# A change to a kernel

A Trainium2 kernel in raw Bass. Each change is traced through the code before it is run; then its result is given, and at the end why.

## The inputs

From the reference program:

~~~python
kernel_name = 'mk_xattn_ffn_d1_seqx_r4_282c24'
~~~

The reference program's inputs, by name, type and shape:

~~~text
x: float32 [32, 256, 256]
ctx_1024: float32 [32, 120, 256]
L0_xattn_Wq: float32 [256, 256]
L0_xattn_Wk: float32 [256, 256]
L0_xattn_Wv: float32 [256, 256]
L0_xattn_Wp: float32 [256, 256]
L0_xattn_bp: float32 [256]
L0_ffn_norm_weight: float32 [256]
L0_ffn_router_weight: float32 [16, 256]
L0_ffn_router_bias: float32 [16]
L0_ffn_fc1_weight: float32 [16, 1024, 256]
L0_ffn_fc1_bias: float32 [16, 1024]
L0_ffn_fc2_weight: float32 [16, 256, 1024]
L0_ffn_fc2_bias: float32 [16, 256]
~~~

## The kernel

This version passes the check below. Parts that the changes do not touch are left out, as marked.

~~~python
import concourse.bass as bass
from concourse import mybir
from contextlib import ExitStack
FP32 = mybir.dt.float32
FP32R = mybir.dt.float32r
BF16 = mybir.dt.bfloat16
FP16 = mybir.dt.float16
I32 = mybir.dt.int32
U32 = mybir.dt.uint32
ALU = mybir.AluOpType
ACT = mybir.ActivationFunctionType
AX = mybir.AxisListType
P = 128
B, S, D = 32, 256, 256
M = 120
H, DH = 16, 16
KD = D // P
TB = S // P
N = B * S
NT = N // P
E = 16
F = 1024
KF = F // P
CAP = N // E
NC = 8
CT = N // NC
TC = NT // NC
GT = CAP // P
# ... lines 29 to 39 left out
FE = 2
def attention_phase(nc, ctx, sem, bank, ident, L, search_consts, x, ctxT, wq, wk, wv, wp, bp, nw, rw, rb, out, xn_table):
    def sb(name, shape, dt):
        return ctx.enter_context(nc.sbuf_tensor(name, shape, dt))
# ... lines 44 to 94 left out
    pool_const, dve_const, search_const = sem("pool_const"), sem("dve_const"), sem("search_const")
# ... lines 96 to 117 left out
    def known(b):
        return isinstance(b, int)
    def batch(i, c, off):
        b, j = 2 * i + c - off, i + (c - off) // 2
        return b, (c - off) % 2, j, not known(b) or 0 <= b < B
    def run(eng, step, first, last):
        lo = last + 2 + (last + 2) % 2
        hi = (B + first) // 2 * 2
# ... lines 126 to 130 left out
        for s in range(hi, B + last):
# ... lines 132 to 134 left out
    def _(sp):
        def load_x(b, u):
            sp.dma_start(X[u][:, :, :], x[bass.ds(b, 1), :, :].rearrange("o (t p) d -> p (o t) d", p=P)) \
                .then_inc(x_loaded[u], 16)
        def load_ctx(b, u):
            sp.dma_start(CTX[u][:, :, :], ctxT[bass.ds(b, 1), :, :].rearrange("o (k p) m -> p (o k) m", p=P)) \
# ... lines 141 to 143 left out
        for t, w, loaded in ((wk_sb, wk, wk_loaded), (wq_sb, wq, w_loaded), (wv_sb, wv, w_loaded), (wp_sb, wp, w_loaded)):
            sp.dma_start(t[:, :, :], w.rearrange("(k p) c -> p k c", p=P)).then_inc(loaded, 16)
        sp.dma_start(bp_sb[:, :], bp.rearrange("(o d) -> o d", o=1).to_broadcast([P, D])).then_inc(w_loaded, 16)
        load_x(1, 1)
        load_ctx(1, 1)
        sp.dma_start(nw_sb[:, :], nw).then_inc(w_loaded, 16)
        sp.dma_start(rw_sb[:, :, :], rw.rearrange("(k p) e -> p k e", p=P)).then_inc(w_loaded, 16)
        sp.dma_start(rb_sb[:, :], rb.rearrange("(o d) -> o d", o=1).to_broadcast([P, E])).then_inc(w_loaded, 16)
        sp.wait_ge(pool_const, NCONST)
        sp.wait_ge(dve_const, 6)
        for u in range(2):
            sp.dma_start(KX[u][MAX_ROW:P:HP, :, :, :, :].bitcast(FP32).rearrange("p n f e m -> p (n f e m)"), ones[:, :]) \
                .then_inc(ones_moved, 16)
        def hold(s, value):
            wait(sp, s, value)
            if not known(value):
                sp.sem_inc(sp_passed, 1)
        def step(i, c):
            def attended():
                b, u, j, live = batch(i, c, 0)
                if live:
# ... lines 165 to 167 left out
                    sp.dma_start(OC[:, :, :].rearrange("p g q -> p (g q)"), PVS[0:P:2, :, :]).then_inc(oc_moved, 16)
            def row_sums():
                b, u, j, live = batch(i, c, 0)
                if live:
# ... lines 172 to 174 left out
                    sp.dma_start(RC[:, :, :].rearrange("p g q -> p (g q)"), PVS[1:P:2, :, :]).then_inc(rc_moved, 16)
            def maxima():
                b, u, j, live = batch(i, c, -1)
                if live:
                    hold(nmT_ready, b + 1)
                    sp.dma_start(QX[u][MAX_ROW:P:HP, :, :].bitcast(FP32), NMT[:, :].bitcast(FP32)).then_inc(max_moved[u], 16)
            def clear_maxima():
                b, u, j, live = batch(i, c, -2)
                if live:
                    hold(score_done, HN * (b - 1))
                    if known(b) and b < 2:
                        hold(dve_const, 6)
                    sp.dma_start(QX[u][MAX_ROW:P:HP, :, :].bitcast(FP32), no_max[:, :]).then_inc(qx_moved[u], 16)
            def queries(term, part, ready):
                b, u, j, live = batch(i, c, -2)
                if live:
                    hold(ready, b + 1)
                    hold(score_done, HN * (b - 1))
                    sp.dma_start(QX[u][term:P:4, :, :].bitcast(FP32).rearrange("p (n e) q -> p n (e q)", e=HE),
                                 part[:, :, :].bitcast(FP32).rearrange("p e q -> p (e q)")).then_inc(qx_moved[u], 16)
            def keys(term, part, ready):
                b, u, j, live = batch(i, c, -2)
                if live:
                    hold(ready, b + 1)
                    hold(score_done, HN * (b - 1))
                    sp.dma_start(KX[u][term:P:4, :, :, :, :].bitcast(FP32).rearrange("p n f e m -> p n (f e m)"),
                                 part[:, :, :, :].bitcast(FP32).rearrange("p f e m -> p (f e m)")).then_inc(kx_moved[u], 16)
            def rows():
                b, u, j, live = batch(i, c, -3)
                if live and not (known(b) and b < 2):
# ... lines 205 to 207 left out
            def context():
                b, u, j, live = batch(i, c, -3)
                if live and not (known(b) and b < 2):
# ... lines 211 to 213 left out
            def store_x1():
                b, u, j, live = batch(i, c, 2)
                if live:
                    hold(x1_ready, b + 1)
                    sp.dma_start(out[bass.ds(b, 1), :, :].rearrange("o (t p) d -> p (o t) d", p=P),
                                 X1[u][:, :, :]).then_inc(x1_stored[u], 16)
            def store_xn2():
                b, u, j, live = batch(i, c, 4)
                if live:
                    hold(xn2_ready, b + 1)
                    sp.dma_start(xn_table.rearrange("(p t) d -> p t d", t=NT)[:, bass.ds(TB * b, TB), :],
# ... lines 225 to 234 left out
            rows()
# ... lines 236 to 239 left out
        run(sp, step, -3, 4)
        for u in range(2):
            sp.wait_ge(x1_stored[u], 16 * (B // 2))
            sp.wait_ge(xn2_stored[u], 16 * (B // 2))
    @block.gpsimd
    def _(pool):
# ... lines 246 to 255 left out
        def step(i, c):
# ... lines 257 to 264 left out
            def normalise(src, mv, rstd, dst, ready):
                pool.sem_inc(pool_passed, 1)
                for t in range(TB):
                    ins = pool.tensor_scalar(dst[:, t, :], src[:, t, :], mv[:, t, 0:1], rstd[:, t:t + 1],
# ... lines 269 to 283 left out
            def rows2():
                b, u, j, live = batch(i, c, 2)
                if live:
                    wait(pool, xn2T_done, b - 1)
                    wait(pool, xn2_stored[u], 16 * j)
                    pool.wait_ge(rstd2_ready, b + 1)
                    normalise(X1[u], mv2[u], rstd2[u], XN2[u], xn2_ready)
            def residual():
                b, u, j, live = batch(i, c, -1)
                if live:
                    if known(b) and b == 0:
                        pool.wait_ge(w_loaded, 16 * 7)
                    wait(pool, x1_ready, b - 1)
                    pool.tensor_tensor(XB[u][:, :, :], X[u][:, :, :],
                                       bp_sb[:, :].rearrange("p (o d) -> p o d", o=1).to_broadcast([P, TB, D]),
                                       ALU.add).then_inc(xb_ready, 1)
            deviations(-2, mv1, ve1, rstd1, 1.0, EPS, stats1_ready, ve1_ready, rstd1_ready)
            rows1()
# ... lines 302 to 310 stand in the diff
        act.activation(warm[:, :], minus_half[:, 0:1], ACT.Exp)
        def step(i, c):
            def exp(k):
                b, u, j, live = batch(i, c, 0)
                if live:
                    act.wait_ge(score_done, HN * b + k // 2 + 1)
                    wait(act, pv_done, HN * (b - 2) + k // 2 + 1)
                    act.activation(PT[u][0:M, HE * k:HE * (k + 1), :], score_bank[k % 2][0:M, :], ACT.Exp, scale=SCALE) \
                        .then_inc(exp_ready, 1)
            def keep_pv(half, ready):
                b, u, j, live = batch(i, c, 0)
                if live:
                    act.wait_ge(pv_done, HN * b + 2 * (half + 1))
                    wait(act, oc_moved, 16 * b)
                    wait(act, rc_moved, 16 * b)
                    act.activation(PVS[:, half, :], pv_bank[half][:, :], ACT.Copy).then_inc(ready, 1)
            def rows():
                b, u, j, live = batch(i, c, -2)
# ... lines 329 to 354 left out
            def keys():
                b, u, j, live = batch(i, c, -2)
                if live:
# ... lines 358 to 361 left out
                    if known(b) and b == 0:
# ... lines 363 to 366 left out
            def rows2():
                b, u, j, live = batch(i, c, 3)
                if live:
                    act.wait_ge(xn2T_done, b + 1)
                    wait(act, logit_done, b - 1)
                    if known(b) and b == 0:
# ... lines 373 to 387 left out
            rows2()
            keep_pv(1, pvs1_ready)
            rows()
# ... lines 391 to 394 left out
    def _(dve):
# ... lines 396 to 400 left out
        def step(i, c):
# ... lines 402 to 425 left out
            def rows():
# ... lines 427 to 480 left out
            rows()
# ... lines 482 to 484 left out
    def _(pe):
        pe.wait_ge(pool_const, 2)
        pe.wait_ge(wk_loaded, 16)
        def step(i, c):
            def transpose_rows(dst, src, done):
                for k in range(KD):
                    for t in range(TB):
                        ins = pe.transpose(dst[:, k * S + t * P:k * S + (t + 1) * P], src[:, t, k * P:(k + 1) * P],
                                           ident[:, :])
                ins.then_inc(done, 1)
            def keys():
                b, u, j, live = batch(i, c, -3)
                if live:
                    pe.wait_ge(ctx_loaded[u], 16 * (j + 1))
                    if known(b) and b < 3:
# ... lines 500 to 507 left out
            def rows():
                b, u, j, live = batch(i, c, -2)
                if live:
                    pe.wait_ge(xn_ready, b + 1)
                    if known(b) and b < 2:
                        wait(pe, xnT_ready, b)
                    elif known(b) and b < 6:
# ... lines 515 to 518 left out
            def queries():
                b, u, j, live = batch(i, c, -2)
                if live:
                    if known(b) and b == 0:
                        pe.wait_ge(w_loaded, 16 * 7)
                    pe.wait_ge(xnT_ready, b + 1)
                    if known(b) and b < 5:
# ... lines 526 to 533 left out
            def values():
                b, u, j, live = batch(i, c, -2)
                if live:
                    pe.wait_ge(ctx_loaded[u], 16 * (j + 1))
                    if known(b) and b < 2:
                        wait(pe, va_ready, b)
                    elif known(b) and b == 2:
# ... lines 541 to 546 left out
            def max_scores(q):
                b, u, j, live = batch(i, c, -1)
                if live:
                    t, n = q // HN, q % HN
                    if q == 0:
                        if known(b) and b == 0:
# ... lines 553 to 560 left out
            def maxima():
                b, u, j, live = batch(i, c, -1)
                if live:
                    pe.wait_ge(max_ready, NQ * (b + 1))
                    if known(b) and b + 1 >= B:
# ... lines 566 to 583 left out
            def weigh(k, off):
                b, u, j, live = batch(i, c, off)
                if live:
                    if k == 0:
                        if known(b) and b + 1 >= B:
# ... lines 589 to 592 left out
                    if k == 2:
                        if known(b) and b + 2 >= B:
# ... lines 595 to 603 left out
            def project():
                b, u, j, live = batch(i, c, 1)
                if live:
                    pe.wait_ge(oT_ready, b + 1)
                    if known(b) and b + 1 >= B:
# ... lines 609 to 616 left out
            def rows2():
                b, u, j, live = batch(i, c, 3)
                if live:
                    pe.wait_ge(xn2_ready, b + 1)
                    if known(b) and b + 4 >= B:
                        pe.wait_ge(ql_ready, B)
# ... lines 623 to 626 left out
            def router_logits():
                b, u, j, live = batch(i, c, 3)
                if live:
                    pe.wait_ge(xn2T_ready, b + 1)
                    if known(b) and b + 4 >= B:
                        pe.wait_ge(nmT_ready, B)
# ... lines 633 to 640 left out
            rows2()
# ... lines 642 to 651 left out
            rows()
# ... lines 653 to 665 left out
def search_constants(pool, consts, same_e, same_e_below, same_e16, zero_row):
    pool.memset(same_e[:, :], 0.0).then_inc(consts, 1)
    pool.memset(zero_row[:, :], 0.0).then_inc(consts, 1)
    n = 2
    for k in range(-(NC - 1), NC):
        pool.wait_ge(consts, n)
        pool.affine_select(out=same_e[:, :], in_=same_e[:, :], compare_op=ALU.not_equal, fill=1.0, base=k * E,
                           pattern=[[-1, P]], channel_multiplier=1).then_inc(consts, 1)
        n += 1
    pool.wait_ge(consts, n)
    pool.affine_select(out=same_e_below[:, :], in_=same_e[:, :], compare_op=ALU.is_gt, fill=0.0, base=0,
                       pattern=[[1, P]], channel_multiplier=-1).then_inc(consts, 1)
    pool.tensor_copy(same_e16[:, :], same_e[:, :]).then_inc(consts, 1)
def sum_experts(eng, tree, src, ready):
    for k, dst in enumerate(tree):
# ... lines 681 to 683 left out
        eng.tensor_tensor(dst[:, :, :], src[:, :, 0:w], src[:, :, w:2 * w], ALU.add).then_inc(ready, 1)
        src = dst
def routed_phase(nc, ctx, sem, bank, ident, L, search_consts, slot_table, first_ranks, xn_table, w1T, b1, w2T, b2, nw, out):
    def sb(name, shape, dt):
        return ctx.enter_context(nc.sbuf_tensor(name, shape, dt))
    def pair(name, shape, dt):
        return [sb(f"{name}{u}", shape, dt) for u in range(2)]
    same_e, same_e_below, same_e16, zero_row = search_consts
    probs = sb("probs", [P, NT, E], FP32)
    W1, W2 = sb("W1", [P, KD, F], FP32), sb("W2", [P, KF, D], FP32)
# ... lines 694 to 696 left out
    XG = pair("XG", [P, GT, D], FP32)
# ... lines 698 to 700 left out
    ones16 = sb("ones16", [P, P], FP16)
    spread = sb("spread", [P, E, NC, TC], FP16)
# ... lines 703 to 705 left out
    row_f, row_of = sb("row_f", [P, E, GT], FP32), sb("row_of", [P, E + 2, GT], I32)
    rows2 = sb("rows2", [P, 2, GT, 2 * P], FP32)
    RI = pair("RI", [P, GT], I32)
    FR, first_place = pair("FR", [P, GT, P], FP32), pair("first_place", [P, GT], FP32)
    before = sb("before", [P, GT, P], FP16)
# ... lines 711 to 717 left out
    B2 = pair("B2", [P, D], FP32)
    II, IO = pair("II", [P, GT], I32), pair("IO", [P, GT], I32)
    GK = pair("GK", [P, GT], FP32)
    XTH, XTL = pair("XTH", [P, KD, CAP], FP32R), pair("XTL", [P, KD, CAP], FP32R)
    hf4 = sb("hf4", [P, 4, CAP], FP32)
    HH, HL = pair("HH", [P, KF, CAP], FP32R), pair("HL", [P, KF, CAP], FP32R)
    Y0 = sb("Y0", [P, GT, D], FP32)
    C = pair("C", [P, GT, D], FP32)
    ranked2 = sb("ranked2", [P, 2, CT], FP32)
    cand, missed, both = (sb(n, [P, 1], U32) for n in ("cand", "missed", "both"))
    bit = [sb(f"bit{u}", [P, 1], U32) for u in range(2)]
    missed_i, cand_i = (sb(n, [P, 1], I32) for n in ("missed_i", "cand_i"))
    count16 = sb("count16", [P, 1], FP16)
    counts = sb("counts", [P, 2], FP32)
    need = sb("need", [P, 8], FP32)
    warm_gelu = sb("warm_gelu", [P, 1], FP32)
    HF = [hf4[:, n, :] for n in range(4)]
    RK = [rows2[:, u, :, :] for u in range(2)]
# ... lines 736 to 742 stand in the diff
    junk = hf4[:, 2:4, :].rearrange("p n s -> p (n s)")
    LP = junk.rearrange("p (j q) -> p j q", j=TC)
    eq = Y0[:, :, :].rearrange("p g d -> p (g d)")
    gt = picked2[:, :, :, :].rearrange("p u r q -> p (u r q)")
    eq_count, gt_count = (C[u][:, :, :].rearrange("p g d -> p (g d)") for u in range(2))
    taken, gates = eq_count.rearrange("p (t e) -> p t e", e=E), gt_count.rearrange("p (j q) -> p j q", j=TC)
    expl = rows2[:, 0, :, :].rearrange("p r w -> p (r w)").rearrange("p (t e) -> p t e", e=E)
    tree_at = rows2[:, 1, :, :].rearrange("p r w -> p (r w)")
    tree, start = [], 0
    for k in range(4):
        w = NT * (E >> (k + 1))
        tree.append(tree_at[:, start:start + w].rearrange("p (t e) -> p t e", t=NT))
        start += w
    xt_bank = bank[0:2]
    h_bank = bank[2:6]
    y_bank = bank[6:8]
    last_bank = [bank[0], bank[1], bank[6], bank[7]]
    logits_t, cnt_bank, first_ends_bank = bank[0:2], bank[2], bank[3]
    ends_bank, taken_bank, gates_bank = bank[4:6], bank[6:8], bank[6:8]
    lp_ready, lt_done = sem("lp_ready"), sem("lt_done")
    step_dve, bit_ready = sem("step_dve"), sem("bit_ready")
    count_ready, total_done = sem("count_ready"), sem("total_done")
# ... lines 765 to 771 stand in the diff
    gathered = [sem(f"gathered{u}") for u in range(2)]
    first_ranked = [sem(f"first_ranked{u}") for u in range(2)]
    first_gated = [sem(f"first_gated{u}") for u in range(2)]
    ranked = [sem(f"ranked{u}") for u in range(2)]
    rank_consts, spread_ready, ends_done, ends_ready = (sem(n) for n in ("rank_consts", "spread_ready", "ends_done", "ends_ready"))
    below_ready, tile_ready, row_ready = sem("below_ready"), sem("tile_ready"), sem("row_ready")
    ri_ready, place_ready, idx_ready = sem("ri_ready"), sem("place_ready"), sem("idx_ready")
    gate_picked, gate_found = sem("gate_picked"), sem("gate_found")
    taken_done, gate_step, gates_ready = sem("taken_done"), sem("gate_step"), sem("gates_ready")
    gates_t_done, table_ready = sem("gates_t_done"), sem("table_ready")
    xt_done, xth_ready, xt_ready = sem("xt_done"), sem("xth_ready"), sem("xt_ready")
    h_done, hf_ready, hh_ready, hl_ready = sem("h_done"), sem("hf_ready"), sem("hh_ready"), sem("hl_ready")
    y_done, y0_ready, c_ready = sem("y_done"), sem("y0_ready"), sem("c_ready")
    added, gk_ready = sem("added"), sem("gk_ready")
    last_done, last_ready, last_c = sem("last_done"), sem("last_ready"), sem("last_c")
    pool_passed, dve_passed = sem("pool_passed_e"), sem("dve_passed_e")
    block = ctx.enter_context(nc.Block())
    @block.sync
    def _(sp):
        def load_1(e):
            sp.wait_ge(w1l_ready, 2 * e)
            sp.dma_start(W1[:, :, :], w1T[bass.ds(e, 1), :, :].rearrange("o (k p) f -> p (o k) f", p=P)) \
                .then_inc(w1_loaded, 16)
        def load_2(e):
            sp.wait_ge(w2l_ready, e)
            sp.dma_start(W2[:, :, :], w2T[bass.ds(e, 1), :, :].rearrange("o (k p) d -> p (o k) d", p=P)) \
                .then_inc(w2_loaded, 16)
        def load_b(e, u, first=False):
            if not first:
                sp.wait_ge(y0_ready, e)
            sp.dma_start(B2[u][:, :], b2[bass.ds(e, 1), :].to_broadcast([P, D])).then_inc(b2_loaded[u], 16)
        sp.dma_start(W1[:, :, :], w1T[0:1, :, :].rearrange("o (k p) f -> p (o k) f", p=P)).then_inc(w1_loaded, 16)
        sp.dma_start(W2[:, :, :], w2T[0:1, :, :].rearrange("o (k p) d -> p (o k) d", p=P)).then_inc(w2_loaded, 16)
        sp.dma_start(NW[:, :], nw).then_inc(c_loaded, 16)
        sp.dma_start(B1[:, :], b1).then_inc(c_loaded, 16)
        load_b(0, 0, True)
# ... lines 808 to 821 stand in the diff
        load_2(3)
        load_b(3, 1)
        with sp.Fori(2, E // 2) as i:
            for u in range(2):
                load_1(2 * i + u)
                load_2(2 * i + u)
# ... lines 828 to 835 stand in the diff
            e = 2 * i + u
            pool.wait_ge(ri_ready, e - 1)
            pool.sem_inc(pool_passed, 1)
            lookup(RK[u], slot_table, RI[u], ranked[u])
        def gather(i, u):
            e = 2 * i + u
            pool.wait_ge(idx_ready, e + 1)
            pool.wait_ge(xt_done, e - 1)
            pool.sem_inc(pool_passed, 1)
            lookup(XG[u], xn_table, II[u], gathered[u])
        def add_up(i, u, first):
            e = 2 * i + u
            pool.wait_ge(c_ready, e + 1)
            if not first:
                pool.wait_ge(added, 16 * GT * e)
            pool.sem_inc(pool_passed, 1)
            for g in range(GT):
                pool.indirect_dma_start(out=out, in_=C[u][:, g, :], in_offset=None, compute_op=ALU.add,
# ... lines 854 to 858 left out
                  allow_small_or_imprecise_dtypes=True).then_inc(rank_consts, 1)
        pool.iota(p_row[:, :], pattern=[[1, P]], base=0, channel_multiplier=0,
                  allow_small_or_imprecise_dtypes=True).then_inc(rank_consts, 1)
        pool.memset(row_of[:, E:E + 2, :], 0).then_inc(rank_consts, 1)
        pool.memset(ones16[:, :], 1.0).then_inc(rank_consts, 1)
        pool.wait_ge(mx_ready, 1)
        pool.tensor_tensor(expl, L[:, :, :], mx[:, :, :].to_broadcast([P, NT, E]), ALU.subtract).then_inc(lx_ready, 1)
        pool.wait_ge(ex_ready, 1)
        sum_experts(pool, tree, expl, sum_ready)
        pool.wait_ge(w1h_ready, 2)
        pool.tensor_tensor(W1L[:, :, :], W1[:, :, :], W1H[:, :, :].bitcast(FP32), ALU.subtract).then_inc(w1l_ready, 2)
        pool.wait_ge(w2h_ready, 1)
        pool.tensor_tensor(W2L[:, :, :], W2[:, :, :], W2H[:, :, :].bitcast(FP32), ALU.subtract).then_inc(w2l_ready, 1)
        pool.wait_ge(w1h_ready, 4)
        for k in range(KD):
            pool.tensor_tensor(W1_1[:, 1, k, :, :], W1[:, k, :].rearrange("p (f c) -> p f c", c=P),
                               W1_1[:, 0, k, :, :].bitcast(FP32), ALU.subtract).then_inc(w1l_ready, 1)
        pool.wait_ge(rsm_ready, 1)
# ... lines 877 to 893 stand in the diff
        add_up(0, 0, True)
        gather(2, 0)
        ranks(3, 0)
        add_up(0, 1, False)
        gather(2, 1)
        with pool.Fori(2, E // 2 - 2) as i:
            ranks(i + 1, 1)
            add_up(i - 1, 0, False)
            gather(i + 1, 0)
            ranks(i + 2, 0)
            add_up(i - 1, 1, False)
            gather(i + 1, 1)
        ranks(E // 2 - 1, 1)
        add_up(E // 2 - 3, 0, False)
        gather(E // 2 - 1, 0)
        add_up(E // 2 - 3, 1, False)
        gather(E // 2 - 1, 1)
        add_up(E // 2 - 2, 0, False)
        add_up(E // 2 - 2, 1, False)
        add_up(E // 2 - 1, 0, False)
        for g in range(GT):
            pool.wait_ge(last_c, g + 1)
            if g == 0:
                pool.wait_ge(added, 16 * GT * (E - 1))
            pool.indirect_dma_start(out=out, in_=C[1][:, g, :], in_offset=None, compute_op=ALU.add,
                                    out_offset=bass.IndirectOffsetOnAxis(ap=IO[1][:, g:g + 1], axis=0)).then_inc(added, 16)
        pool.wait_ge(added, 16 * GT * E)
    @block.vector
    def _(dve):
        n = [0]
        def then(ins):
            n[0] += 1
            ins.then_inc(step_dve, 1)
            dve.wait_ge(step_dve, n[0])
        def decide(turn, r):
            m = 3 * ROUNDS * turn + (base + 3 * r)
            dve.tensor_scalar(junk, LT, cand[:, :].bitcast(FP32), None, ALU.is_ge, ALU.add,
                              accum_out=count16[:, :]).then_inc(count_ready, 1)
# ... lines 932 to 943 stand in the diff
        dve.tensor_reduce(mx[:, :, 0], L[:, :, :], axis=AX.X, op=ALU.max).then_inc(mx_ready, 1)
        dve.wait_ge(lt_done, 1)
        for j in range(2):
            ins = dve.tensor_copy(LT[:, 512 * j:512 * (j + 1)], logits_t[j][:, :])
        then(ins)
        dve.tensor_scalar(junk, LT, 0.0, None, ALU.is_ge, ALU.add, accum_out=count16[:, :]).then_inc(count_ready, 1)
        dve.memset(bit[0][:, :], 1 << 30).then_inc(bit_ready, 1)
        dve.wait_ge(total_done, 1)
        then(dve.tensor_scalar(missed_i[:, :], cnt_bank[:, 0:1], GMAX, None, ALU.is_lt))
        then(dve.tensor_scalar(cand_i[:, :], missed_i[:, :], 31, 31, ALU.logical_shift_left, ALU.arith_shift_right))
        dve.wait_ge(bit_ready, 1)
        then(dve.tensor_scalar(cand[:, :], cand_i[:, :].bitcast(U32), bit[0][:, :], None, ALU.bitwise_xor))
        base = n[0]
        for r in range(31 % ROUNDS):
            decide(0, r)
        with dve.Fori(0, 31 // ROUNDS) as turn:
            for r in range(31 % ROUNDS, 31 % ROUNDS + ROUNDS):
                decide(turn, r)
# ... lines 962 to 964 left out
        thr = cand[:, :].bitcast(FP32)
        dve.tensor_scalar(gt, LT, thr, None, ALU.is_gt, ALU.add, accum_out=counts[:, 0:1]).then_inc(step_dve, 1)
        dve.tensor_scalar(eq, LT, thr, None, ALU.is_equal, ALU.add, accum_out=counts[:, 1:2]).then_inc(step_dve, 1)
        n[0] += 2
        dve.wait_ge(step_dve, n[0])
# ... lines 970 to 978 left out
        def spread_of(lo, hi):
            dve.tensor_tensor(spread[:, lo:hi, :, :],
                              ident[:, :].rearrange("p (c e o) -> p e c o", e=E, o=1)[:, lo:hi, :, :].to_broadcast([P, hi - lo, NC, TC]),
                              prefix[:, P - 1:CT:P].rearrange("p (a b j) -> p a b j", a=1, b=1).to_broadcast([P, hi - lo, NC, TC]),
# ... lines 983 to 985 left out
        def tiles(g):
# ... lines 987 to 998 left out
            dve.tensor_copy(row_of[:, lo:hi, :], row_f[:, lo:hi, :]).then_inc(row_ready, 1)
        def gate_values():
            dve.wait_ge(taken_done, 1)
            dve.wait_ge(probs_ready, 1)
# ... lines 1003 to 1016 left out
            dve.tensor_tensor(gates.rearrange("p j (c e) -> p c j e", e=E), probs[:, :, :].rearrange("p (c j) e -> p c j e", j=TC),
                              gate_scale[:, :, :].rearrange("p (c j) o -> p c j o", j=TC).to_broadcast([P, NC, TC, E]),
                              ALU.mult).then_inc(gates_ready, 1)
        def next_rows(e, u):
            dve.tensor_copy(RI[u][:, :], row_of[:, bass.ds(e + 2, 1), :].rearrange("p o r -> p (o r)")).then_inc(ri_ready, 1)
        def numbers(e, u, at):
            tile = tile_of[:, bass.ds(e, 1), :].rearrange("p o r -> p (o r)")
            dve.scalar_tensor_tensor(II[u][:, :], at[u][:, :], float(NT), tile, ALU.mult, ALU.add)
            dve.scalar_tensor_tensor(out_row[:, bass.ds(e, 1), :].rearrange("p o r -> p (o r)"), tile, float(P), at[u][:, :],
                                     ALU.mult, ALU.add).then_inc(idx_ready, 1)
# ... lines 1027 to 1039 left out
        def find_first(u):
            dve.wait_ge(first_ranked[u], 16 * GT)
            count(u, FR, first_place, range(GT))
            dve.wait_ge(place_ready, u + 1)
            numbers(u, u, first_place)
# ... lines 1045 to 1047 left out
        def find(i, u, r):
# ... lines 1049 to 1052 left out
            if r == GT - 1:
                dve.wait_ge(gathered[u], 16 * GT * i)
# ... lines 1055 to 1064 left out
        def split_1(e, half):
# ... lines 1066 to 1068 left out
            dve.tensor_tensor(W1L[:, :, fs], W1[:, :, fs], W1H[:, :, fs].bitcast(FP32), ALU.subtract).then_inc(w1l_ready, 1)
# ... lines 1070 to 1073 left out
        def columns(i, u):
            e = 2 * i + u
            dve.wait_ge(xt_done, e + 1)
            for k in range(KD):
                ins = dve.tensor_scalar(XTH[u][:, k, :], xt_bank[k][:, :], NW[:, k:k + 1], None, ALU.mult)
            ins.then_inc(xth_ready, 1)
            dve.wait_ge(xth_ready, e + 1)
            for k in range(KD):
                ins = dve.scalar_tensor_tensor(XTL[u][:, k, :], xt_bank[k][:, :], NW[:, k:k + 1],
                                               XTH[u][:, k, :].bitcast(FP32), ALU.mult, ALU.subtract)
            ins.then_inc(xt_ready, 1)
# ... lines 1085 to 1094 left out
        def contributions(i, u, first=False):
# ... lines 1096 to 1102 left out
            dve.wait_ge(idx_ready, e + 1)
# ... lines 1104 to 1115 left out
        def turn(i, u):
            e = 2 * i + u
            split_1(e, 0)
            split_1(e, 1)
            columns(i, u)
            find_gates(i + u, 1 - u)
            contributions(i - 1, u, False)
            split_2(e - 1)
            hidden(i, u)
        dve.wait_ge(rank_consts, 5)
        dve.wait_ge(prefix_ready, 1)
        spread_of(0, 2)
        dve.wait_ge(ends_done, 1)
        ends_of(0, 2, first_ends_bank[:, 0:2 * NT])
        dve.wait_ge(ends_ready, 1)
        tiles(0)
        then(dve.scalar_tensor_tensor(eq, eq_count, need[:, 4:5], eq, ALU.is_le, ALU.mult))
        dve.tensor_tensor(chosen, gt, eq, ALU.add).then_inc(chosen_ready, 1)
        spread_of(2, E)
        find_first(0)
        gate_values()
# ... lines 1137 to 1143 stand in the diff
        next_rows(0, 0)
# ... lines 1145 to 1156 stand in the diff
            if f < GT:
                find(1, 0, f)
            low(0, 1, f)
        split_1(2, 0)
        split_1(2, 1)
        columns(1, 0)
        pick_first(0)
        pick_first(1)
        find_gates(1, 0)
        for r in range(GT):
            find(1, 1, r)
        find_gates(1, 1)
        contributions(0, 0, True)
        split_2(1)
        hidden(1, 0)
        tiles(3)
        split_1(3, 0)
        split_1(3, 1)
        columns(1, 1)
        find_gates(2, 0)
        contributions(0, 1, True)
        split_2(2)
        hidden(1, 1)
        tiles(4)
        with dve.Fori(2, E // 2 - 1) as i:
            turn(i, 0)
            turn(i, 1)
        turn(E // 2 - 1, 0)
        split_1(E - 1, 0)
        split_1(E - 1, 1)
        columns(E // 2 - 1, 1)
# ... lines 1188 to 1194 stand in the diff
        dve.wait_ge(added, 16 * GT * (E - 2))
        dve.wait_ge(c_ready, E - 1)
        dve.wait_ge(idx_ready, E)
        dve.tensor_copy(IO[1][:, :], out_row[:, E - 1, :])
        dve.wait_ge(gate_found, E)
        dve.tensor_copy(GK[1][:, :], all_gates[:, E - 1, :]).then_inc(gk_ready, 1)
        dve.wait_ge(gk_ready, E)
        dve.wait_ge(b2_loaded[1], 16 * (E // 2))
        for g in range(GT):
            dve.wait_ge(last_done, g + 1)
            dve.tensor_tensor(Y0[:, g, :], last_bank[g][:, 0:D], B2[1][:, :], ALU.add).then_inc(last_ready, 1)
            dve.wait_ge(last_ready, g + 1)
            dve.tensor_scalar(C[1][:, g, :], Y0[:, g, :], GK[1][:, g:g + 1], None, ALU.mult).then_inc(last_c, 1)
    @block.scalar
    def _(act):
        def split_1(e, half):
            fs = slice(F // 2 * half, F // 2 * (half + 1))
            act.wait_ge(w1_loaded, 16 * (e + 1))
            act.wait_ge(h_done, KF * e - KF // 2 * (1 - half))
            act.activation(W1H[:, :, fs], W1[:, :, fs], ACT.Copy).then_inc(w1h_ready, 1)
# ... lines 1215 to 1228 left out
        def hidden(i, u, first=False):
            e = 2 * i + u
            for f in range(KF):
                gelu(i, u, f)
                if f == 0 and not first:
                    act.wait_ge(y_done, e - 1)
                if f:
                    high(i, u, f - 1)
            high(i, u, KF - 1)
        act.wait_ge(lx_ready, 1)
        act.activation(expl, expl, ACT.Exp).then_inc(ex_ready, 1)
        act.wait_ge(w1_loaded, 16)
        act.activation(W1H[:, :, :], W1[:, :, :], ACT.Copy).then_inc(w1h_ready, 2)
        act.wait_ge(w2_loaded, 16)
        act.activation(W2H[:, :, :], W2[:, :, :], ACT.Copy).then_inc(w2h_ready, 1)
        act.wait_ge(w1_loaded, 32)
        for k in range(KD):
            act.activation(W1_1[:, 0, k, :, :], W1[:, k, :].rearrange("p (f c) -> p f c", c=P), ACT.Copy).then_inc(w1h_ready, 1)
# ... lines 1247 to 1253 stand in the diff
            ins = act.activation(table_rows[:, TC // 2 * k:TC // 2 * (k + 1), 1, :],
                                 gates_bank[k][:, :].rearrange("p (j q) -> p j q", q=P), ACT.Copy)
        ins.then_inc(table_ready, 1)
        hidden(0, 0, True)
        hidden(0, 1, True)
        with act.Fori(1, E // 2 - 1) as i:
            for u in range(2):
                split_1(2 * i + u, 0)
                split_1(2 * i + u, 1)
                split_2(2 * i + (u - 1))
                hidden(i, u)
        split_1(E - 2, 0)
        split_1(E - 2, 1)
        split_2(E - 3)
        hidden(E // 2 - 1, 0)
        split_1(E - 1, 0)
# ... lines 1270 to 1282 stand in the diff
    def _(pe):
        pe.wait_ge(lp_ready, 1)
        for j in range(TC):
            ins = pe.transpose(logits_t[j // 4][:, P * (j % 4):P * (j % 4 + 1)], LP[:, j, :], ident[:, :])
        ins.then_inc(lt_done, 1)
        def total(turn, r):
            pe.wait_ge(count_ready, ROUNDS * turn + (r + 1))
            pe.matmul(cnt_bank[:, 0:1], same_e16[:, :], count16[:, :], start=True, stop=True).then_inc(total_done, 1)
        for r in range(32 % ROUNDS or ROUNDS):
            total(0, r)
        with pe.Fori(1, 32 // ROUNDS) as turn:
            for r in range(ROUNDS):
                total(turn, r)
        pe.wait_ge(count_ready, 33)
        pe.matmul(cnt_bank[:, 0:2], same_e[:, :], counts[:, :], start=True, stop=True)
        pe.matmul(cnt_bank[:, 2:4], same_e_below[:, :], counts[:, :], start=True, stop=True).then_inc(total_done, 1)
        def columns(i, u, first=False):
            e = 2 * i + u
            pe.wait_ge(gathered[u], 16 * GT * (i + 1))
            if not first:
                pe.wait_ge(xt_ready, e)
            for k in range(KD):
                for g in range(GT):
                    ins = pe.transpose(xt_bank[k][:, g * P:(g + 1) * P], XG[u][:, g, k * P:(k + 1) * P], ident[:, :])
            ins.then_inc(xt_done, 1)
# ... lines 1308 to 1315 left out
            for k in range(KD):
                ins = three(h_bank[f % 4][:, :], high[k], low[k], XTH[u][:, k, :], XTL[u][:, k, :], k == 0, k == KD - 1)
            ins.then_inc(h_done, 1)
        def up(i, u, fs, first=False):
            e = 2 * i + u
            for f in fs:
                w = slice(f * P, (f + 1) * P)
                if f == 0:
                    pe.wait_ge(xt_ready, e + 1)
                if f % (KF // 2) == 0:
                    pe.wait_ge(w1l_ready, 2 * e + 2 * f // KF + 1)
                product(i, u, f, [W1H[:, k, w] for k in range(KD)], [W1L[:, k, w] for k in range(KD)], first)
        def up_1():
            pe.wait_ge(xt_ready, 2)
            pe.wait_ge(w1l_ready, 4)
            for f in range(KF):
                product(0, 1, f, [HH[1][:, f, k * P:(k + 1) * P] for k in range(KD)],
                        [HH[1][:, f, (KD + k) * P:(KD + k + 1) * P] for k in range(KD)])
# ... lines 1334 to 1348 stand in the diff
                  start=True, stop=True).then_inc(ends_done, 1)
        pe.wait_ge(chosen_ready, 1)
        for j in range(TC):
            ins = pe.transpose(taken_bank[j // 4][:, P * (j % 4):P * (j % 4 + 1)], chosen[:, P * j:P * (j + 1)], ident[:, :])
        ins.then_inc(taken_done, 1)
        pe.wait_ge(spread_ready, 2)
        pe.matmul(ends_bank[0][:, 0:6 * NT], ones16[:, :], spread[:, 2:8, :, :].rearrange("p e c j -> p (e c j)"),
                  start=True, stop=True)
        pe.matmul(ends_bank[1][:, :], ones16[:, :], spread[:, 8:16, :, :].rearrange("p e c j -> p (e c j)"),
                  start=True, stop=True).then_inc(ends_done, 1)
        pe.wait_ge(gates_ready, 1)
# ... lines 1360 to 1383 stand in the diff
            for g in range(GT // 2):
                ins = down_block(last_bank[g][:, 0:D], 1, g, f)
                if f == KF - 1:
                    ins.then_inc(last_done, 1)
        pe.wait_ge(y0_ready, E)
        for g in range(GT // 2, GT):
            for f in range(KF):
                ins = down_block(last_bank[g][:, 0:D], 1, g, f)
            ins.then_inc(last_done, 1)
def program(nc, x, ctxT, wq, wk, wv, wp, bp, nw, rw, rb, w1T, b1, w2T, b2, out):
    xn_table = nc.dram_tensor("xn_table", [N, D], FP32, kind="Internal").ap()
    slot_table = nc.dram_tensor("slot_table", [E * NT, 2 * P], FP32, kind="Internal").ap()
    first_ranks = nc.dram_tensor("first_ranks", [FE * NT, P], FP32, kind="Internal").ap()
    with ExitStack() as ctx:
        def sem(name):
            return ctx.enter_context(nc.semaphore(name))
        bank = [ctx.enter_context(nc.psum_tensor(f"bank{n}", [P, 512], FP32)) for n in range(8)]
        ident = ctx.enter_context(nc.sbuf_tensor("ident", [P, P], FP32))
        L = ctx.enter_context(nc.sbuf_tensor("L", [P, NT, E], FP32))
        search_consts = [ctx.enter_context(nc.sbuf_tensor(name, shape, dt)) for name, shape, dt in
                         (("same_e", [P, P], FP32), ("same_e_below", [P, P], FP32), ("same_e16", [P, P], FP16),
                          ("zero_row", [P, CT], FP32))]
        with ExitStack() as phase:
            attention_phase(nc, phase, sem, bank, ident, L, search_consts, x, ctxT, wq, wk, wv, wp, bp, nw, rw, rb, out, xn_table)
        with ExitStack() as phase:
            routed_phase(nc, phase, sem, bank, ident, L, search_consts, slot_table, first_ranks, xn_table, w1T, b1, w2T, b2,
                         nw, out.rearrange("b s d -> (b s) d"))
def kernel(**inputs):
# ... lines 1412 to 1434 left out
    out = nc.dram_tensor("out_dram", (B, S, D), FP32, kind="ExternalOutput").ap()
# ... lines 1436 to 1438 left out
~~~

## The check

Each version is built for the chip and then run in the instruction-level simulator with its race detector on. The run must end, and the outputs must be finite and agree with the reference within bounds. A version can fail by a data race, a semaphore race, a deadlock, NaN or inf, wrong values, a read of memory that it has not written, or a refusal by the build. The simulator fills memory that was never written with NaN and refuses most reads of bytes that still belong to an earlier tile.

## Change 1, to the kernel above

~~~diff
--- before.py
+++ after.py
@@ -302,9 +302,10 @@
             attended()
             residual()
             rows2()
+            if known(i) and 2 * i + c == B - 1:
+                search_constants(pool, search_const, *search_consts)
             deviations(1, mv2, ve2, rstd2, 1.0 + EPS, EPS * EPS, stats2_ready, ve2_ready, rstd2_ready)
         run(pool, step, -2, 2)
-        search_constants(pool, search_const, *search_consts)
     @block.scalar
     def _(act):
         act.wait_ge(pool_const, NCONST)
@@ -736,7 +737,7 @@
     picked = [picked2[:, u, :, :] for u in range(2)]
     prefix, chosen = ranked2[:, 0, :], ranked2[:, 1, :]
     first_rows = [ranked2[:, u, :].rearrange("p (r w) -> p r w", w=2 * P) for u in range(2)]
-    table_rows = rows2[:, :, :, :].rearrange("p u r w -> p (u r w)").rearrange("p (j s q) -> p j s q", s=2, q=P)
+    table_rows = W1[:, :, :].rearrange("p k f -> p (k f)").rearrange("p (j s q) -> p j s q", s=2, q=P)
     W1_1 = HH[1][:, :, :].rearrange("p f (s k c) -> p s k f c", s=2, k=KD)
     mx, rsm = gate_total, no_gate
     LT = hf4[:, 0:2, :].rearrange("p n s -> p (n s)")
@@ -765,7 +766,7 @@
     mx_ready, lx_ready, ex_ready = sem("mx_ready"), sem("lx_ready"), sem("ex_ready")
     sum_ready, rsm_ready, probs_ready = sem("sum_ready"), sem("rsm_ready"), sem("probs_ready")
     need_ready, prefix_ready, chosen_ready = sem("need_ready"), sem("prefix_ready"), sem("chosen_ready")
-    first_stored, slot_stored = sem("first_stored"), sem("slot_stored")
+    first_stored, early_stored, slot_stored = sem("first_stored"), sem("early_stored"), sem("slot_stored")
     w1_loaded, w2_loaded, c_loaded = sem("w1_loaded"), sem("w2_loaded"), sem("c_loaded")
     w1h_ready, w1l_ready, w2h_ready, w2l_ready = (sem(n) for n in ("w1h_ready", "w1l_ready", "w2h_ready", "w2l_ready"))
     b2_loaded = [sem(f"b2_loaded{u}") for u in range(2)]
@@ -808,14 +809,20 @@
         load_b(1, 1, True)
         load_1(1)
         load_2(1)
-        load_1(2)
         sp.wait_ge(prefix_ready, 1)
         for e in range(FE):
             sp.dma_start(first_ranks.rearrange("(e c j) p -> e c (j p)", e=FE, c=NC)[e], prefix[e:P:E, :]) \
                 .then_inc(first_stored, 16)
         sp.wait_ge(table_ready, 1)
-        sp.dma_start(slot_table.rearrange("(e c j) w -> c e (j w)", e=E, c=NC),
-                     table_rows.rearrange("p j s q -> p (j s q)")).then_inc(slot_stored, 16)
+        rows = table_rows.rearrange("p j s q -> p (j s q)")
+        for e in (2, 0, 1, 3):
+            sp.dma_start(slot_table.rearrange("(e c j) w -> e c (j w)", e=E, c=NC)[e], rows[e:P:E, :]).then_inc(early_stored, 16)
+        for c in range(NC):
+            sp.dma_start(slot_table.rearrange("(e c j) w -> c e (j w)", e=E, c=NC)[c, 4:E, :], rows[E * c + 4:E * (c + 1), :]) \
+                .then_inc(slot_stored, 16)
+        sp.wait_ge(early_stored, 64)
+        sp.wait_ge(slot_stored, 16 * NC)
+        load_1(2)
         load_2(2)
         load_b(2, 0)
         load_1(3)
@@ -828,8 +835,8 @@
                 load_b(2 * i + u, u)
     @block.gpsimd
     def _(pool):
-        def lookup(dst, table, rows, done):
-            for g in range(GT):
+        def lookup(dst, table, rows, done, gs=range(GT)):
+            for g in gs:
                 pool.indirect_dma_start(out=dst[:, g, :], out_offset=None, in_=table,
                                         in_offset=bass.IndirectOffsetOnAxis(ap=rows[:, g:g + 1], axis=0)).then_inc(done, 16)
         def ranks(i, u):
@@ -877,17 +884,21 @@
         pool.tensor_tensor(probs[:, :, :], expl, rsm[:, :, :].to_broadcast([P, NT, E]), ALU.mult).then_inc(probs_ready, 1)
         pool.wait_ge(first_stored, 16 * FE)
         pool.wait_ge(row_ready, 1)
-        for u in range(2):
-            lookup(FR[u], first_ranks, row_of[:, u, :], first_ranked[u])
-        for u in range(2):
-            pool.wait_ge(idx_ready, u + 1)
-            lookup(XG[u], xn_table, II[u], gathered[u])
-        pool.wait_ge(slot_stored, 16)
+        lookup(FR[0], first_ranks, row_of[:, 0, :], first_ranked[0])
+        lookup(FR[1], first_ranks, row_of[:, 1, :], first_ranked[1], range(GT // 2))
+        pool.wait_ge(idx_ready, 1)
+        lookup(XG[0], xn_table, II[0], gathered[0])
+        lookup(FR[1], first_ranks, row_of[:, 1, :], first_ranked[1], range(GT // 2, GT))
+        pool.wait_ge(idx_ready, 2)
+        lookup(XG[1], xn_table, II[1], gathered[1])
+        pool.wait_ge(early_stored, 64)
+        pool.wait_ge(probs_ready, 1)
         ranks(1, 0)
         for u in range(2):
             lookup(first_rows[u], slot_table, row_of[:, u, :], first_gated[u])
         gather(1, 0)
         ranks(1, 1)
+        pool.wait_ge(slot_stored, 16 * NC)
         ranks(2, 0)
         gather(1, 1)
         ranks(2, 1)
@@ -932,12 +943,12 @@
             dve.tensor_scalar(bit[(r + 1) % 2][:, :], bit[r % 2][:, :], 1, None, ALU.logical_shift_right) \
                 .then_inc(bit_ready, 1)
             dve.wait_ge(bit_ready, ROUNDS * turn + (r + 2))
-            dve.tensor_tensor(both[:, :], cand[:, :], bit[(r + 1) % 2][:, :], ALU.bitwise_xor).then_inc(step_dve, 1)
+            dve.tensor_scalar(both[:, :], cand[:, :], bit[(r + 1) % 2][:, :], None, ALU.bitwise_xor).then_inc(step_dve, 1)
             dve.wait_ge(total_done, ROUNDS * turn + (r + 2))
             dve.tensor_scalar(missed[:, :], cnt_bank[:, 0:1], GMAX, bit[r % 2][:, :], ALU.is_lt, ALU.mult) \
                 .then_inc(step_dve, 1)
             dve.wait_ge(step_dve, m + 2)
-            dve.tensor_tensor(cand[:, :], both[:, :], missed[:, :], ALU.bitwise_xor).then_inc(step_dve, 1)
+            dve.tensor_scalar(cand[:, :], both[:, :], missed[:, :], None, ALU.bitwise_xor).then_inc(step_dve, 1)
             dve.wait_ge(step_dve, m + 3)
         dve.tensor_copy(LP.rearrange("p j (c e) -> p j c e", e=E),
                         L[:, :, :].rearrange("p (c j) e -> p j c e", j=TC)).then_inc(lp_ready, 1)
@@ -1137,7 +1148,6 @@
         dve.wait_ge(ends_done, 2)
         ends_of(2, 8, ends_bank[0][:, 0:6 * NT])
         ends_of(8, 16, ends_bank[1][:, :])
-        find_first(1)
         dve.wait_ge(ends_ready, 3)
         tiles(1)
         dve.wait_ge(row_ready, 2)
@@ -1145,12 +1155,13 @@
         next_rows(1, 1)
         dve.wait_ge(c_loaded, 32)
         columns(0, 0)
+        find_first(1)
         dve.wait_ge(table_ready, 1)
         dve.sem_inc(y0_ready, 1)
         for f in range(KF):
             if f == 2:
                 tiles(2)
-            if f == KF // 2:
+            if f == 5:
                 columns(0, 1)
             low(0, 0, f)
         for f in range(KF):
@@ -1188,7 +1199,7 @@
         contributions(E // 2 - 2, 1)
         split_2(E - 2)
         for f in range(KF):
-            if f == KF // 2:
+            if f == 2:
                 contributions(E // 2 - 1, 0)
                 split_2(E - 1)
             low(E // 2 - 1, 1, f)
@@ -1247,7 +1258,7 @@
         act.wait_ge(c_loaded, 32)
         act.activation(warm_gelu[:, :], NW[:, 0:1], ACT.Gelu)
         act.wait_ge(prefix_ready, 1)
-        act.wait_ge(probs_ready, 1)
+        act.wait_ge(w1l_ready, 4)
         act.activation(table_rows[:, :, 0, :], prefix.rearrange("p (j q) -> p j q", q=P), ACT.Copy)
         act.wait_ge(gates_t_done, 1)
         for k in range(2):
@@ -1270,13 +1281,13 @@
         split_1(E - 1, 1)
         split_2(E - 2)
         for f in range(KF):
-            if f == KF // 2:
+            if f == 2:
                 high(E // 2 - 1, 1, f - 1)
                 split_2(E - 1)
             gelu(E // 2 - 1, 1, f)
             if f == 0:
                 act.wait_ge(y_done, E - 2)
-            if f and f != KF // 2:
+            if f and f != 2:
                 high(E // 2 - 1, 1, f - 1)
         high(E // 2 - 1, 1, KF - 1)
     @block.tensor
@@ -1334,15 +1345,20 @@
         def down_block(o, u, g, f):
             w = slice(g * P, (g + 1) * P)
             return three(o, HH[u][:, f, w], HL[u][:, f, w], W2H[:, f, :], W2L[:, f, :], f == 0, f == KF - 1)
-        def down(i, u):
+        def down(i, u, between=None):
             e = 2 * i + u
             pe.wait_ge(y0_ready, e + 1)
             pe.wait_ge(w2l_ready, e + 1)
             pe.wait_ge(hl_ready, KF * (e + 1))
             for g in range(GT):
+                if g == GT // 2 and between:
+                    columns(*between)
                 for f in range(KF):
                     ins = down_block(y_bank[g // 2][:, (g % 2) * D:(g % 2 + 1) * D], u, g, f)
             ins.then_inc(y_done, 1)
+        def keep_clock(times):
+            for _ in range(times):
+                pe.matmul(first_ends_bank[:, :], ones16[:, :], spread[:, 8:16, :, :].rearrange("p e c j -> p (e c j)"), start=True, stop=True)
         pe.wait_ge(rank_consts, 5)
         pe.wait_ge(spread_ready, 1)
         pe.matmul(first_ends_bank[:, 0:2 * NT], ones16[:, :], spread[:, 0:2, :, :].rearrange("p e c j -> p (e c j)"),
@@ -1360,24 +1376,23 @@
         for j in range(TC):
             ins = pe.transpose(gates_bank[j // 4][:, P * (j % 4):P * (j % 4 + 1)], gates[:, j, :], ident[:, :])
         ins.then_inc(gates_t_done, 1)
+        keep_clock(3)
         columns(0, 0, True)
-        up(0, 0, range(KF // 2), True)
+        keep_clock(5)
+        up(0, 0, range(5), True)
         columns(0, 1)
-        up(0, 0, range(KF // 2, KF), True)
+        up(0, 0, range(5, KF), True)
         up_1()
         with pe.Fori(0, E // 2 - 2) as i:
             for u in range(2):
-                columns(i + 1, u)
-                down(i, u)
+                down(i, u, (i + 1, u))
                 up(i + 1, u, range(KF))
-        columns(E // 2 - 1, 0)
-        down(E // 2 - 2, 0)
+        down(E // 2 - 2, 0, (E // 2 - 1, 0))
         up(E // 2 - 1, 0, range(KF))
-        columns(E // 2 - 1, 1)
-        down(E // 2 - 2, 1)
-        up(E // 2 - 1, 1, range(KF // 2))
+        down(E // 2 - 2, 1, (E // 2 - 1, 1))
+        up(E // 2 - 1, 1, range(2))
         down(E // 2 - 1, 0)
-        up(E // 2 - 1, 1, range(KF // 2, KF))
+        up(E // 2 - 1, 1, range(2, KF))
         pe.wait_ge(w2l_ready, E)
         for f in range(KF):
             pe.wait_ge(hl_ready, KF * (E - 1) + (f + 1))
~~~

### Trace

1. Hunks in order.
   - `search_constants` moves into Pool's attention step.
   - `table_rows` moves from `rows2` to `W1`.
   - Semaphore `early_stored` is added.
   - SP splits the slot store into 4+8 DMAs and delays `load_1(2)`.
   - `lookup` gains `gs`, and Pool's start-up is reordered.
   - Two XORs become `tensor_scalar`.
   - DVE `find_first(1)` moves after `columns(0, 0)`, and `columns(0, 1)` goes to f == 5.
   - The final split point on DVE and ACT goes from f 4 to 2.
   - ACT waits on `w1l_ready` 4 instead of `probs_ready`.
   - PE `down` takes an interleaved `columns`, and `keep_clock` writes bank[3].

2. Search constants. `run(pool, step, -2, 2)` gives hi = (32-2)//2*2 = 30 and `range(hi, B + last)` = 30..33. Step 31 is therefore static and met once. The prologue ends near 4, and in the dynamic loop `known(i)` is false. The buffers come from the outer context, so attention's own tensors do not overlap them. The added code waits only on its own `consts` increments (2, 3, ...), so it cannot be held by another engine.

3. Size of the new table. TC = 8, so `table_rows` is 8*2*128 = 2048 floats; `W1` is 2*1024 = 2048. The prefix copy fills s=0 and the two gate copies fill s=1, so nothing in the view is left unwritten.

4. Is expert 1's weight still in `W1` when ACT overwrites it? `load_1(1)` waits `w1l_ready` 2. ACT splits it into `W1_1`, then Pool subtracts with two increments after an initial 2. `act.wait_ge(w1l_ready, 4)` needs all of them, so both readers have finished. The next writer is `load_1(2)`, now behind `early_stored` 64 and `slot_stored` 128. These are the exact totals of 4 and 8 DMAs at 16 each, so no partial completion can satisfy them.

5. Does dropping `probs_ready` on ACT uncover `rows2`? ACT's copies into `table_rows` no longer write there. Pool's `ranks(1, 0)` is the next writer of `expl`'s bytes, and `pool.wait_ge(probs_ready, 1)` was added before it. DVE's reading of the tree precedes `rsm_ready`, which Pool waited on earlier. The Pool-to-DMA order is explicit.

6. Store shapes. `rows[e:P:E, :]` is 8 partitions by 2048, against the DRAM view [8, 2048]. `rows[E*c+4:E*(c+1), :]` is 12 by 2048, against `[c, 4:E, :]`. Experts 0-3 plus 4-15 for each c cover the whole table. The strided partition slice has the same form as `prefix[e:P:E, :]`.

7. Can a lookup read slots not yet stored? `ranks(1, 0)` uses expert 2 (`next_rows(0, 0)` copies `row_of` at e+2), the first rows are experts 0 and 1, and `ranks(1, 1)` is expert 3. All sit under `early_stored` 64. Expert 4 in `ranks(2, 0)` follows `slot_stored` 128. A detector that charged each indirect read with the whole table would object. However, the four `add_up` DMAs per expert already go to `out` with no wait among them, so whole-table charging would fail the passing version.

8. The first gate lookups overwrite `prefix` and `chosen`. `prefix` readers: the stores (`first_stored` 32), ACT's copy (`table_ready`, then SP, then `early_stored`), and the DVE spread, which precedes the gates. `chosen` is read by PE transposes before `taken_done`, which DVE waits on before `gates_ready`. The same chain covers it.

9. Start-up order. Pool gathers XG[0] after `idx_ready` 1, then issues the remaining half of FR[1]. DVE's `columns(0, 0)` needs only XG[0], after which `find_first(1)` needs `first_ranked[1]` 64 = 32+32. That gives `idx_ready` 2, XG[1], and PE's `columns(0, 1)`. No link points backwards. PE does f 0..4 and then columns; DVE does low 0..4 and then columns. The bodies of `count` and `low` are left out.

10. XOR operands. A U32 [P,1] pointer with `bitwise_xor` already appears in `tensor_scalar(cand, ..., bit[0], ...)`. The Trainium skill's page on DVE scalar operands says a 4-byte pointer reaches the lane as raw bits in bit-vector mode. `bit_ready` and `step_dve` m+2 order the pointer operands, and the increments are unchanged.

11. `keep_clock`: is bank[3] still being read? `ends_of(0, 2, ...)` reads it, then `dve.wait_ge(ends_ready, 1)` stands before `gate_values`, whose `gates_ready` PE has waited on. Later writers of that bank are PE products. The Trainium skill's TensorE page says matmuls start and complete in program order. `spread` 8:16 is 8*8*8 = 512 columns, one bank, and was waited on by `spread_ready` 2.

12. `down` with `between`, first trip. down(0) needs `y0_ready` 1 (the `sem_inc`), `w2l_ready` 1 and `hl_ready` 8; none needs DVE's `columns(1, 0)`. At g == 2, columns(1,0) waits `gathered[0]` 128 and `xt_ready` 2, both from earlier code. It writes banks 0 and 1 while the y groups use 6 and 7. No open accumulation group is split, since g=1 has finished.

13. Middle trip: does down(e), now ahead of columns(e+2), wait on anything behind DVE's columns(e+2)? It needs contributions(e-1), split_2(e) and hidden(e). DVE's turn e+1 contains the first two and turn e the last, all ahead of turn e+2. Pool's gather(e+2) follows add_up(e-2), whose contribution lies in turn e, and needs `xt_done` e+1. No cycle forms.

14. Tail. PE runs down(13) with columns(15), up f 0,1, down(14), then f 2..7. Before its f == 2 block DVE has run contributions 0..13, giving `y0_ready` 15, and split_2(14) giving `w2l_ready` 15, so down(14) can run. DVE's low(1) needs ACT's `high(..., 1)`, which precedes ACT's split_2(15) at f == 2. `high` covers 0..7 once each. The `w1l_ready` test at f = 4 falls in the second range, as before, and is still met.

15. SP's delay: `table_ready` depends on gates, probabilities and `w1l_ready` 4, none of which needs `load_1(2)`. Readers of expert 2 wait `w1_loaded` 48, so delay costs time only.

16. Weighing: no fault was found. The riskiest access is the slot table placed in `W1`, closed by `act.wait_ge(w1l_ready, 4)` before and the two store waits ahead of `load_1(2)` after. The partial-table lookups carry the rest of the doubt, along with unprinted helper bodies. The forecast is a pass.

Verdict before the run: it passes the check (chance of passing: 84 in 100).

### Result

The version passed the check. It also gave the right result on a Trainium2 chip.

## Why change 1 passed

A near version failed with a data race:

~~~text
RaceCondition: Single-core race (core 0)
WRITE(rows2) without proper synchronization with prior op READ(rows2) that updates slot_stored to 16, but this WRITE only waited on slot_stored >= 0. Both are SDMA packets (numbered per (queue, engine) ring, over the whole run, in the order their producers registered them): prior is packets on HWDGE queue of SP (qSPDynamicHW) engines 0,1,2,3,4,5,6,7,8,9,10,11 (#473 on engine 0); current is packets on SWDGE queue 0 (qPoolDynamic) engines 0,1,2,3,4,5,6,7,8,9,10,11,12,13,14,15 (#16 on engine 0): different DMA queues, and nothing but a waited semaphore orders packets across queues. Remedy: wait th [cut]
[cut]
~~~

From that version to this one:

~~~diff
--- before.py
+++ after.py
@@ -738,5 +738,5 @@
     prefix, chosen = ranked2[:, 0, :], ranked2[:, 1, :]
     first_rows = [ranked2[:, u, :].rearrange("p (r w) -> p r w", w=2 * P) for u in range(2)]
-    table_rows = rows2[:, :, :, :].rearrange("p u r w -> p (u r w)").rearrange("p (j s q) -> p j s q", s=2, q=P)
+    table_rows = W1[:, :, :].rearrange("p k f -> p (k f)").rearrange("p (j s q) -> p j s q", s=2, q=P)
     W1_1 = HH[1][:, :, :].rearrange("p f (s k c) -> p s k f c", s=2, k=KD)
     mx, rsm = gate_total, no_gate
@@ -810,5 +810,4 @@
         load_1(1)
         load_2(1)
-        load_1(2)
         sp.wait_ge(prefix_ready, 1)
         for e in range(FE):
@@ -822,4 +821,7 @@
             sp.dma_start(slot_table.rearrange("(e c j) w -> c e (j w)", e=E, c=NC)[c, 4:E, :], rows[E * c + 4:E * (c + 1), :]) \
                 .then_inc(slot_stored, 16)
+        sp.wait_ge(early_stored, 64)
+        sp.wait_ge(slot_stored, 16 * NC)
+        load_1(2)
         load_2(2)
         load_b(2, 0)
@@ -891,4 +893,5 @@
         lookup(XG[1], xn_table, II[1], gathered[1])
         pool.wait_ge(early_stored, 64)
+        pool.wait_ge(probs_ready, 1)
         ranks(1, 0)
         for u in range(2):
@@ -1256,5 +1259,5 @@
         act.activation(warm_gelu[:, :], NW[:, 0:1], ACT.Gelu)
         act.wait_ge(prefix_ready, 1)
-        act.wait_ge(probs_ready, 1)
+        act.wait_ge(w1l_ready, 4)
         act.activation(table_rows[:, :, 0, :], prefix.rearrange("p (j q) -> p j q", q=P), ACT.Copy)
         act.wait_ge(gates_t_done, 1)
~~~

The easiest break was the slot table's storage. ACT fills `table_rows`, SP stores it in 4+8 DMAs, and Pool starts `ranks(1, 0)` after `early_stored` 64 only, while the eight `slot_stored` DMAs may still be reading. `ranks(1, 0)` writes `RK[0]`, part of `rows2`.

In the near version `table_rows` also lay in `rows2`. The message names that pair: a WRITE(rows2) from `qPoolDynamic` against an SP READ(rows2) that takes `slot_stored` to 16, with a wait of only `slot_stored >= 0`. The reader's engines 0 to 11 match the 12 rows of `rows[E * c + 4:E * (c + 1), :]`.

Here `table_rows = W1[...]`, so Pool's lookups no longer touch the bytes being stored. The new home needs its own order. `act.wait_ge(w1l_ready, 4)` puts ACT's write after Pool's subtractions from `W1`. The waits `early_stored` 64 and `slot_stored` 128 hold `load_1(2)` until all twelve stores have read it. Pool's added `probs_ready` wait orders its read of `expl` before `ranks(1, 0)` overwrites `rows2`.

The rule, in the message and on the Trainium skill's DMA page, is that only a waited completion semaphore orders DMAs on different queues.

The trace in hindsight. The forecast was right. Step 4 decided it: it checked every reader and writer around `W1`, with counts 64 and 128 that recount correctly; step 5 covered the freed `rows2`. Step 2 rested partly on the unprinted body of `run`, and steps 5, 9 and 14 on unprinted DVE and ACT helper lines. Step 7's argument from `add_up` was a guess about the checker; the pass settles that lookups of experts 0 to 3 may run while stores of experts 4 to 15 are in flight. The pass also settles the doubts over start-up order, the interleaved `down` and the tail split at f == 2.

To carry over. When a DMA store is split so that a consumer may start after part of it, check whether what that consumer writes shares bytes with the source of the stores still in flight; when the source moves, check the earlier readers and the next loader of its new home.
